# A change to a kernel

A Trainium2 kernel in Tile for eight cores. Each change is traced through the code before it is run; then its result is given, and at the end why.

## The inputs

From the reference program:

~~~python
kernel_name = 'mk_adj_preln_d1_adj_r2_38cd06'
_drawn_inputs = setup_float32
def setup_float32(seed: int=0):
    np.random.seed(seed)
    _w = jnp.asarray
    def _rec_inputs():
        import jax
        import jax.numpy as jnp
        _gk = jax.random.key(0)
        x = 7.22e-05 + 1 * jax.random.normal(jax.random.fold_in(_gk, 1), (128, 128, 512), jnp.float32)
        _a = jax.random.bernoulli(jax.random.fold_in(_gk, 2), 0.03125, (128, 128, 128))
        _a = jnp.logical_or(_a, jnp.swapaxes(_a, -1, -2))
        _a = jnp.logical_or(_a, jnp.eye(128, dtype=bool))
        _af = _a.astype(jnp.float32)
        _af = _af * jax.random.uniform(jax.random.fold_in(_gk, 3), (128, 128, 128), jnp.float32, 0.05, 4.42607)
        adj = _af
        return (x, adj)
    x, adj = _rec_inputs()
    def _L0_gnn_setup():
        import jax, jax.numpy as jnp
        import numpy as np
        NUM_HEADS = 16
        key = jax.random.key(0)
        ks = jax.random.split(key, 7)
        B, N, D = (16, 256, 512)
        return {'x': jax.random.normal(ks[0], (B, N, D), dtype=jnp.float32), 'spatial_encoding': jax.random.normal(ks[1], (B, N, N), dtype=jnp.float32), 'edge_encoding': jax.random.normal(ks[2], (B, N, N), dtype=jnp.float32), 'Wq': jax.random.normal(ks[3], (D, D), dtype=jnp.float32) * D ** (-0.5), 'Wk': jax.random.normal(ks[4], (D, D), dtype=jnp.float32) * D ** (-0.5), 'Wv': jax.random.normal(ks[5], (D, D), dtype=jnp.float32) * D ** (-0.5), 'Wo': jax.random.normal(ks[6], (D, D), dtype=jnp.float32) * D ** (-0.5)}
    _L0_gnn_all = _L0_gnn_setup()
    _L0_gnn_in = {k: v for k, v in _L0_gnn_all.items() if k in ('Wq', 'Wk', 'Wv', 'Wo')}
    del _L0_gnn_all
    return {'x': x, 'adj': adj, 'L0_gnn_Wq': _L0_gnn_in['Wq'], 'L0_gnn_Wk': _L0_gnn_in['Wk'], 'L0_gnn_Wv': _L0_gnn_in['Wv'], 'L0_gnn_Wo': _L0_gnn_in['Wo']}
def setup_float32(seed=0):
    import zlib
    import numpy as np
    out = dict(_drawn_inputs(seed))
    spreads = {}
    factors = {'L0_gnn_Wq': 2.917, 'L0_gnn_Wk': 2.876}
    for name, (base, spread) in spreads.items():
        noise = np.random.default_rng([zlib.crc32(name.encode()), seed]).standard_normal(out[name].shape)
        drawn = base * np.exp(spread * noise) if base else spread * noise
        out[name] = jnp.asarray(drawn.astype(out[name].dtype))
    for name, factor in factors.items():
        out[name] = (out[name] * factor).astype(out[name].dtype)
    return out
def setup_inputs():
    return {k: jnp.asarray(v).astype(jnp.bfloat16) for k, v in setup_float32(0).items()}
~~~

## The kernel

This version passes the check below.

~~~python
import concourse.bass as bass
import concourse.tile as tile
from concourse import mybir
from concourse.libnrt import PhysicalAddress, get_dma_mask_from_physical, logical_to_physical_core_id
from concourse.masks import make_identity
BF = mybir.dt.bfloat16
F32 = mybir.dt.float32
ALU = mybir.AluOpType
ACT = mybir.ActivationFunctionType
AX = mybir.AxisListType
ENG = mybir.EngineType
NB = 16
GB = 4
D = 512
CH = 2
ND = 8
NCH = NB // CH
SCALE = D ** -0.5
EPS = 1e-5
def input_shard_spec():
    ax = ("core_a", "core_b", "hbm")
    return {"x": (ax, None, None), "adj": (ax, None, None)}
def rank0_route(arm):
    rank = arm.logical % 8
    dst_phys = logical_to_physical_core_id(arm.logical - rank, arm.node_id_4)
    pa = PhysicalAddress.from_phys(dst_phys, node_id=arm.node_id_4)
    mask = get_dma_mask_from_physical(arm.pa.phys, dst_phys)
    return rank, pa, mask
def inbound(arm):
    total = 0
    base = arm.logical - arm.logical % 8
    for r in range(1, 8):
        src = logical_to_physical_core_id(base + r, arm.node_id_4)
        total += bin(get_dma_mask_from_physical(src, arm.pa.phys)).count("1")
    return total
def kernel(tc: tile.TileContext, ins: dict, outs: list) -> None:
    nc = tc.nc
    x, adj, out = ins["x"], ins["adj"], outs[0]
    W = [ins["L0_gnn_Wq"], ins["L0_gnn_Wk"], ins["L0_gnn_Wv"], ins["L0_gnn_Wo"]]
    with (
        tc.sbuf_pool(name="const", bufs=1) as cp,
        tc.sbuf_pool(name="big", bufs=1) as bp,
        tc.sbuf_pool(name="work", bufs=2) as wp,
        tc.psum_pool(name="psc", bufs=1) as psc,
        tc.psum_pool(name="ppj", bufs=2) as ppj,
        tc.psum_pool(name="pav", bufs=1) as pav,
    ):
        recv = bp.tile([128, 7, NB - ND, D], BF, name="recv")
        rdram = nc.dram_tensor("rdram", [7, ND, 128, D], BF)
        x_sb = [bp.tile([128, GB, D], BF, name=f"x{g}") for g in range(NB // GB)]
        adjR = [bp.tile([128, GB, 4, 128], BF, name=f"adj{g}") for g in range(NB // GB)]
        y_sb = [bp.tile([128, CH, D], BF, name=f"y{c}") for c in range(NCH)]
        nc.scalar.preload_act_table_set("natural_log_exp_and_others")
        ident = cp.tile([128, 128], BF, name="ident")
        make_identity(nc, ident[:])
        red = cp.tile([128, 32], F32, name="red")
        nc.vector.tensor_reduce(red[:], ident[:].rearrange("p (r i) -> p i r", r=4), axis=AX.X, op=ALU.add)
        i2r = cp.tile([128, 32], BF, name="i2r")
        nc.vector.tensor_scalar(i2r[:], red[:], 2.0, None, op0=ALU.mult)
        ones = cp.tile([128, 32], BF, name="ones")
        nc.vector.memset(ones[:], 1.0)
        mhalf = cp.tile([128, 1], F32, name="mhalf")
        nc.vector.memset(mhalf[:], -0.5)
        def landing(r, c):
            lo = c * CH
            if lo < ND:
                return rdram[r - 1, lo:lo + CH].rearrange("b p d -> p b d")
            return recv[:, r - 1, lo - ND:lo - ND + CH]
        def load_x(g):
            nc.sync.dma_start(out=x_sb[g][:], in_=x[g * GB:(g + 1) * GB].rearrange("b p d -> p b d"))
        def load_adj(g):
            for r in range(4):
                for bb in range(GB):
                    nc.sync.dma_start(out=adjR[g][32 * r:32 * r + 32, bb], in_=adj[g * GB + bb].rearrange("(q j) k -> j q k", q=4))
        w_sb = []
        load_x(0)
        for i in range(4):
            t = wp.tile([128, 4, D], BF, name=f"w{i}", tag="w", bufs=2)
            nc.sync.dma_start(out=t[:], in_=W[i].rearrange("(o p) d -> p o d", p=128))
            w_sb.append(t)
        load_adj(0)
        for g in range(1, NB // GB):
            load_x(g)
            load_adj(g)
        wT = [cp.tile([128, 4, D], BF, name=f"wT{i}") for i in range(4)]
        def prep_w(i):
            t = wT[i]
            for ic in range(4):
                ps = ppj.tile([128, D], BF, name="wtp", tag="pj")
                for o in range(4):
                    nc.tensor.transpose(ps[:, o * 128:(o + 1) * 128], w_sb[i][:, o, ic * 128:(ic + 1) * 128], ident[:])
                if ic % 2:
                    nc.scalar.copy(t[:, ic], ps[:])
                else:
                    nc.vector.tensor_copy(t[:, ic], ps[:])
        wqT, wkT, wvT, woT = wT
        NG = NB // GB
        hTs, qTs, kTs, vs = {}, {}, {}, {}
        def ln_hT(g, bb):
            if bb == 0:
                hTs[g] = wp.tile([128, 4, GB * 128], BF, name="hT")
            xb = x_sb[g][:, bb]
            st = wp.tile([128, 6], F32, name="st", bufs=4)
            nc.vector.bn_stats(st[:], xb)
            mv = wp.tile([128, 2], F32, name="mv", bufs=4)
            nc.vector.bn_aggr(mv[:], st[:])
            ve = wp.tile([128, 1], F32, name="ve", bufs=4)
            nc.gpsimd.tensor_scalar(ve[:], mv[:, 1:2], EPS, None, op0=ALU.add)
            rs = wp.tile([128, 1], F32, name="rs", bufs=4)
            nc.gpsimd.tensor_tensor(rs[:], ve[:], mhalf[:], op=ALU.pow)
            hn = wp.tile([128, D], BF, name="hn", bufs=3)
            nc.vector.tensor_scalar(hn[:], xb, mv[:, 0:1], rs[:], op0=ALU.subtract, op1=ALU.mult)
            ps = ppj.tile([128, 4, 128], BF, name="hTp", tag="pj")
            for ic in range(4):
                nc.tensor.transpose(ps[:, ic], hn[:, ic * 128:(ic + 1) * 128], ident[:])
            nc.vector.tensor_scalar(hTs[g][:, :, bb * 128:(bb + 1) * 128], ps[:], 0.0, None, op0=ALU.max)
        def qk(g, o):
            if o == 0:
                qTs[g] = wp.tile([128, 4, GB * 128], BF, name="qT")
                kTs[g] = wp.tile([128, 4, GB * 128], BF, name="kT")
            for w, dst, sc in ((wqT, qTs[g], SCALE), (wkT, kTs[g], 1.0)):
                ps = ppj.tile([128, 512], F32, name="qkp", tag="pj")
                for ic in range(4):
                    nc.tensor.matmul(ps[:], w[:, ic, o * 128:(o + 1) * 128], hTs[g][:, ic], start=ic == 0, stop=ic == 3)
                nc.scalar.mul(dst[:, o], ps[:], sc)
        def vproj(g, bb):
            if bb == 0:
                vs[g] = wp.tile([128, GB, D], BF, name="v")
            ps = ppj.tile([128, 512], F32, name="vp", tag="pj")
            for ic in range(4):
                nc.tensor.matmul(ps[:], hTs[g][:, ic, bb * 128:(bb + 1) * 128], wvT[:, ic], start=ic == 0, stop=ic == 3)
            nc.vector.tensor_copy(vs[g][:, bb], ps[:])
        Ps = {}
        oTs = {}
        def scores(b):
            g, bb = divmod(b, GB)
            cs = slice(bb * 128, (bb + 1) * 128)
            qT, kT = qTs[g], kTs[g]
            T = psc.tile([128, 4, 4, 128], F32, name="T", tag="sc")
            for q in range(4):
                for r in range(4):
                    p = slice(32 * r, 32 * r + 32)
                    nc.tensor.matmul(T[:, r, :, 32 * q:32 * q + 32], adjR[g][p, bb, q], i2r[p, :].unsqueeze(1).to_broadcast([32, 4, 32]),
                                     start=q == 0, stop=False, tile_position=(32 * r, 0), skip_group_check=True)
            for o in range(4):
                for r in range(4):
                    p = slice(32 * r, 32 * r + 32)
                    nc.tensor.matmul(T[:, r, o], kT[p, o, cs], qT[p, o, cs], start=False, stop=o == 3,
                                     tile_position=(32 * r, 0), skip_group_check=True)
            P = wp.tile([128, 4, 4, 128], BF, name="P")
            for r in range(4):
                nc.scalar.activation(P[:, r], T[:, r], ACT.Exp)
            Ps[b] = P
        def av(b):
            g, bb = divmod(b, GB)
            P, v = Ps.pop(b), vs[g]
            O = pav.tile([128, 4, 128], F32, name="O", tag="O")
            Z = pav.tile([128, 4, 128], F32, name="Z", tag="Z")
            for r in range(4):
                nc.tensor.matmul(Z[32 * r:32 * r + 32], ones[:], P[:, r], start=True, stop=True, tile_position=(0, 32 * r))
            for o in range(4):
                for r in range(4):
                    h = 4 * o + r
                    nc.tensor.matmul(O[32 * r:32 * r + 32, o], v[:, bb, 32 * h:32 * h + 32], P[:, r, o], start=True, stop=True,
                                     tile_position=(0, 32 * r), skip_group_check=True)
            lz = wp.tile([128, 4, 128], F32, name="lz")
            nc.scalar.activation(lz[:], Z[:], ACT.Ln)
            rz = wp.tile([128, 4, 128], F32, name="rz")
            nc.scalar.activation(rz[:], lz[:], ACT.Exp, scale=-1.0)
            oT = wp.tile([128, 4, 128], BF, name="oT", bufs=3)
            nc.vector.tensor_tensor(oT[:], rz[:], O[:], op=ALU.mult)
            oTs[b] = oT
        def outproj(b):
            g, bb = divmod(b, GB)
            oT = oTs.pop(b)
            yp = ppj.tile([128, 512], F32, name="yp", tag="pj")
            for ic in range(4):
                nc.tensor.matmul(yp[:], oT[:, ic], woT[:, ic], start=ic == 0, stop=ic == 3)
            nc.vector.tensor_tensor(y_sb[b // CH][:, b % CH], yp[:], x_sb[g][:, bb], op=ALU.add)
        def send(cc, c):
            for arm in tc.SwitchCoreId([ENG.Pool, ENG.SP], n=128):
                rank, pa, mask = rank0_route(arm)
                if rank == 0:
                    cc.wait_entry_barrier(synchronizes=[])
                    nc.sync.dma_start(out=out[c * CH:(c + 1) * CH].rearrange("b p d -> p b d"), in_=y_sb[c][:])
                    cc.wait_inc(cc.sems[c], inbound(arm), acquire=[landing(r, c) for r in range(1, 8)])
                    for r in range(1, 8):
                        lo = r * NB + c * CH
                        nc.sync.dma_start(out=out[lo:lo + CH].rearrange("b p d -> p b d"), in_=landing(r, c))
                else:
                    cc.remote_dma(landing(rank, c), y_sb[c][:], remote_sem=cc.sems[c],
                                  pid=pa.pnc, routing_id=pa.rid, dma_engine_mask=mask)
        with tc.collective(replica_groups=[list(range(8))], shared_outs=[recv[:], rdram[:]], sems=NCH) as cc:
            prep_w(0)
            for bb in range(GB):
                ln_hT(0, bb)
            for i in range(1, 4):
                prep_w(i)
            for o in range(4):
                qk(0, o)
            for bb in range(GB):
                vproj(0, bb)
            for bb in range(GB):
                ln_hT(1, bb)
            for b in range(NB):
                g, bb = divmod(b, GB)
                scores(b)
                if g + 1 < NG:
                    qk(g + 1, bb)
                    vproj(g + 1, bb)
                av(b)
                if g + 2 < NG:
                    ln_hT(g + 2, bb)
                if b >= 1:
                    outproj(b - 1)
                    if (b - 1) % CH == CH - 1:
                        send(cc, (b - 1) // CH)
            outproj(NB - 1)
            send(cc, NCH - 1)
~~~

## The check

Each version is built for the chip and then run in the instruction-level simulator with its race detector on. The run must end, and the outputs must be finite and agree with the reference within bounds. A version can fail by a data race, a semaphore race, a deadlock, NaN or inf, wrong values, a read of memory that it has not written, or a refusal by the build. The simulator fills memory that was never written with NaN and refuses most reads of bytes that still belong to an earlier tile. Tile gives a tile its slot at its first write; tiles of one tag take their slots in the order in which the code first writes them, while other ready work may be reordered; a deadlock over slots is found when the kernel is built.

## Change 1, to the kernel above

~~~diff
--- before.py
+++ after.py
@@ -1,10 +1,12 @@
 import concourse.bass as bass
 import concourse.tile as tile
 from concourse import mybir
+from concourse.dve_ops import TENSOR_TENSOR_REDUCE_ADD_MAX
 from concourse.libnrt import PhysicalAddress, get_dma_mask_from_physical, logical_to_physical_core_id
 from concourse.masks import make_identity
 BF = mybir.dt.bfloat16
 F32 = mybir.dt.float32
+I32 = mybir.dt.int32
 ALU = mybir.AluOpType
 ACT = mybir.ActivationFunctionType
 AX = mybir.AxisListType
@@ -12,9 +14,10 @@
 NB = 16
 GB = 4
 D = 512
-CH = 2
-ND = 8
-NCH = NB // CH
+CHUNKS = [(0, 4), (4, 8), (8, 12), (12, 14), (14, 15), (15, 16)]
+NCH = len(CHUNKS)
+ND = 12
+BIG = 2.0 ** 58
 SCALE = D ** -0.5
 EPS = 1e-5
 def input_shard_spec():
@@ -49,7 +52,8 @@
         rdram = nc.dram_tensor("rdram", [7, ND, 128, D], BF)
         x_sb = [bp.tile([128, GB, D], BF, name=f"x{g}") for g in range(NB // GB)]
         adjR = [bp.tile([128, GB, 4, 128], BF, name=f"adj{g}") for g in range(NB // GB)]
-        y_sb = [bp.tile([128, CH, D], BF, name=f"y{c}") for c in range(NCH)]
+        y_sb = [bp.tile([128, hi - lo, D], BF, name=f"y{c}") for c, (lo, hi) in enumerate(CHUNKS)]
+        chunk_of = {b: c for c, (lo, hi) in enumerate(CHUNKS) for b in range(lo, hi)}
         nc.scalar.preload_act_table_set("natural_log_exp_and_others")
         ident = cp.tile([128, 128], BF, name="ident")
         make_identity(nc, ident[:])
@@ -57,15 +61,30 @@
         nc.vector.tensor_reduce(red[:], ident[:].rearrange("p (r i) -> p i r", r=4), axis=AX.X, op=ALU.add)
         i2r = cp.tile([128, 32], BF, name="i2r")
         nc.vector.tensor_scalar(i2r[:], red[:], 2.0, None, op0=ALU.mult)
+        red2 = cp.tile([128, 4], F32, name="red2")
+        nc.vector.tensor_tensor(red2[:], red[:, 0:4], red[:, 4:8], op=ALU.add)
+        sel = cp.tile([128, 4, 128], BF, name="sel")
+        nc.vector.tensor_scalar(sel[:], red2[:].unsqueeze(2).to_broadcast([128, 4, 128]), -1.0, None, op0=ALU.mult)
+        mpad = cp.tile([128, 4, 32], BF, name="mpad")
+        nc.vector.memset(mpad[:], 0.0)
+        tiny = cp.tile([128, 1], F32, name="tiny")
+        nc.vector.memset(tiny[:], 2.0 ** -62)
+        adjn = cp.tile([128, NB, 128], BF, name="adjn")
+        az = cp.tile([128, NB], F32, name="az")
+        flags = [cp.tile([128, hi - lo], F32, name=f"flag{c}") for c, (lo, hi) in enumerate(CHUNKS)]
         ones = cp.tile([128, 32], BF, name="ones")
         nc.vector.memset(ones[:], 1.0)
         mhalf = cp.tile([128, 1], F32, name="mhalf")
         nc.vector.memset(mhalf[:], -0.5)
+        mx, mn, ab, zr, sh = [cp.tile([128, 4, 4], F32, name=n) for n in ("mx", "mn", "ab", "zr", "sh")]
+        mT = cp.tile([128, 128], BF, name="mT")
+        oTx = cp.tile([128, 4, 128], BF, name="oTx")
+        Px = cp.tile([128, 4, 4, 128], BF, name="Px")
         def landing(r, c):
-            lo = c * CH
+            lo, hi = CHUNKS[c]
             if lo < ND:
-                return rdram[r - 1, lo:lo + CH].rearrange("b p d -> p b d")
-            return recv[:, r - 1, lo - ND:lo - ND + CH]
+                return rdram[r - 1, lo:hi].rearrange("b p d -> p b d")
+            return recv[:, r - 1, lo - ND:hi - ND]
         def load_x(g):
             nc.sync.dma_start(out=x_sb[g][:], in_=x[g * GB:(g + 1) * GB].rearrange("b p d -> p b d"))
         def load_adj(g):
@@ -79,9 +98,13 @@
             nc.sync.dma_start(out=t[:], in_=W[i].rearrange("(o p) d -> p o d", p=128))
             w_sb.append(t)
         load_adj(0)
+        nc.sync.dma_start(out=adjn[:], in_=adj.rearrange("b q k -> q b k"))
         for g in range(1, NB // GB):
             load_x(g)
             load_adj(g)
+        amax = cp.tile([128, NB], F32, name="amax")
+        nc.vector.tensor_reduce(amax[:], adjn[:], axis=AX.X, op=ALU.max, apply_absolute_value=True)
+        nc.vector.tensor_scalar(az[:], amax[:], 0.0, None, op0=ALU.is_equal)
         wT = [cp.tile([128, 4, D], BF, name=f"wT{i}") for i in range(4)]
         def prep_w(i):
             t = wT[i]
@@ -116,8 +139,8 @@
             nc.vector.tensor_scalar(hTs[g][:, :, bb * 128:(bb + 1) * 128], ps[:], 0.0, None, op0=ALU.max)
         def qk(g, o):
             if o == 0:
-                qTs[g] = wp.tile([128, 4, GB * 128], BF, name="qT")
-                kTs[g] = wp.tile([128, 4, GB * 128], BF, name="kT")
+                qTs[g] = wp.tile([128, 4, GB * 128], BF, name="qT", bufs=3)
+                kTs[g] = wp.tile([128, 4, GB * 128], BF, name="kT", bufs=3)
             for w, dst, sc in ((wqT, qTs[g], SCALE), (wkT, kTs[g], 1.0)):
                 ps = ppj.tile([128, 512], F32, name="qkp", tag="pj")
                 for ic in range(4):
@@ -125,35 +148,34 @@
                 nc.scalar.mul(dst[:, o], ps[:], sc)
         def vproj(g, bb):
             if bb == 0:
-                vs[g] = wp.tile([128, GB, D], BF, name="v")
+                vs[g] = wp.tile([128, GB, D], BF, name="v", bufs=3)
             ps = ppj.tile([128, 512], F32, name="vp", tag="pj")
             for ic in range(4):
                 nc.tensor.matmul(ps[:], hTs[g][:, ic, bb * 128:(bb + 1) * 128], wvT[:, ic], start=ic == 0, stop=ic == 3)
             nc.vector.tensor_copy(vs[g][:, bb], ps[:])
         Ps = {}
         oTs = {}
-        def scores(b):
+        def bias_qk_T(b, T):
             g, bb = divmod(b, GB)
             cs = slice(bb * 128, (bb + 1) * 128)
-            qT, kT = qTs[g], kTs[g]
-            T = psc.tile([128, 4, 4, 128], F32, name="T", tag="sc")
             for q in range(4):
                 for r in range(4):
                     p = slice(32 * r, 32 * r + 32)
                     nc.tensor.matmul(T[:, r, :, 32 * q:32 * q + 32], adjR[g][p, bb, q], i2r[p, :].unsqueeze(1).to_broadcast([32, 4, 32]),
                                      start=q == 0, stop=False, tile_position=(32 * r, 0), skip_group_check=True)
-            for o in range(4):
-                for r in range(4):
-                    p = slice(32 * r, 32 * r + 32)
-                    nc.tensor.matmul(T[:, r, o], kT[p, o, cs], qT[p, o, cs], start=False, stop=o == 3,
-                                     tile_position=(32 * r, 0), skip_group_check=True)
-            P = wp.tile([128, 4, 4, 128], BF, name="P")
+            return [(o, r, kTs[g][32 * r:32 * r + 32, o, cs], qTs[g][32 * r:32 * r + 32, o, cs]) for o in range(4) for r in range(4)]
+        def exp_scores(T, P):
             for r in range(4):
                 nc.scalar.activation(P[:, r], T[:, r], ACT.Exp)
-            Ps[b] = P
-        def av(b):
+            return P
+        def scores(b):
+            T = psc.tile([128, 4, 4, 128], F32, name="T", tag="sc")
+            for o, r, k, q in bias_qk_T(b, T):
+                nc.tensor.matmul(T[:, r, o], k, q, start=False, stop=o == 3, tile_position=(32 * r, 0), skip_group_check=True)
+            Ps[b] = exp_scores(T, wp.tile([128, 4, 4, 128], BF, name="P"))
+        def weighted(b, P, oT, flag):
             g, bb = divmod(b, GB)
-            P, v = Ps.pop(b), vs[g]
+            v = vs[g]
             O = pav.tile([128, 4, 128], F32, name="O", tag="O")
             Z = pav.tile([128, 4, 128], F32, name="Z", tag="Z")
             for r in range(4):
@@ -163,30 +185,88 @@
                     h = 4 * o + r
                     nc.tensor.matmul(O[32 * r:32 * r + 32, o], v[:, bb, 32 * h:32 * h + 32], P[:, r, o], start=True, stop=True,
                                      tile_position=(0, 32 * r), skip_group_check=True)
-            lz = wp.tile([128, 4, 128], F32, name="lz")
-            nc.scalar.activation(lz[:], Z[:], ACT.Ln)
-            rz = wp.tile([128, 4, 128], F32, name="rz")
+            lz = wp.tile([128, 512], F32, name="lz")
+            nc.scalar.activation(lz[:], Z[:].rearrange("p o q -> p (o q)"), ACT.Ln, bias=tiny[:])
+            rz = wp.tile([128, 512], F32, name="rz")
             nc.scalar.activation(rz[:], lz[:], ACT.Exp, scale=-1.0)
+            nc.vector.tensor_tensor(oT[:].rearrange("p o q -> p (o q)"), rz[:], O[:].rearrange("p o q -> p (o q)"), op=ALU.mult)
+            if flag is not None:
+                junk = wp.tile([128, 512], BF, name="junk")
+                nc.vector.custom_op(TENSOR_TENSOR_REDUCE_ADD_MAX, out=junk[:], in0=Z[:].rearrange("p o q -> p (o q)"), in1=rz[:],
+                                    s0=0.0, s1=1.0, accum_out=flag)
+        def av(b):
+            c = chunk_of[b]
             oT = wp.tile([128, 4, 128], BF, name="oT", bufs=3)
-            nc.vector.tensor_tensor(oT[:], rz[:], O[:], op=ALU.mult)
+            i = b - CHUNKS[c][0]
+            weighted(b, Ps.pop(b), oT, flags[c][:, i:i + 1])
             oTs[b] = oT
-        def outproj(b):
+        def project_out(b, oT):
             g, bb = divmod(b, GB)
-            oT = oTs.pop(b)
+            c = chunk_of[b]
             yp = ppj.tile([128, 512], F32, name="yp", tag="pj")
             for ic in range(4):
                 nc.tensor.matmul(yp[:], oT[:, ic], woT[:, ic], start=ic == 0, stop=ic == 3)
-            nc.vector.tensor_tensor(y_sb[b // CH][:, b % CH], yp[:], x_sb[g][:, bb], op=ALU.add)
+            nc.vector.tensor_tensor(y_sb[c][:, b - CHUNKS[c][0]], yp[:], x_sb[g][:, bb], op=ALU.add)
+        def outproj(b):
+            project_out(b, oTs.pop(b))
+        def exact_softmax(b):
+            g, bb = divmod(b, GB)
+            cs = slice(bb * 128, (bb + 1) * 128)
+            S = psc.tile([128, 4, 4, 128], F32, name="S", tag="sc")
+            for c in range(4):
+                for r in range(4):
+                    p = slice(32 * r, 32 * r + 32)
+                    nc.tensor.matmul(S[32 * c:32 * c + 32, r], i2r[p, :], adjR[g][p, bb, c].unsqueeze(1).to_broadcast([32, 4, 128]),
+                                     start=True, stop=False, tile_position=(32 * r, 32 * c), skip_group_check=True)
+            for o in range(4):
+                for r in range(4):
+                    p = slice(32 * r, 32 * r + 32)
+                    nc.tensor.matmul(S[:, r, o], qTs[g][p, o, cs], kTs[g][p, o, cs], start=False, stop=o == 3,
+                                     tile_position=(32 * r, 0), skip_group_check=True)
+            nc.vector.tensor_reduce(mx[:], S[:], axis=AX.X, op=ALU.max)
+            nc.vector.tensor_reduce(mn[:], S[:], axis=AX.X, op=ALU.min)
+            nc.vector.scalar_tensor_tensor(ab[:], mn[:], -1.0, mx[:], op0=ALU.mult, op1=ALU.max)
+            nc.vector.tensor_scalar(zr[:], ab[:], 0.0, 30000.0, op0=ALU.is_equal, op1=ALU.mult)
+            nc.vector.tensor_tensor(sh[:], zr[:], mx[:], op=ALU.add)
+            nc.vector.tensor_copy(mpad[:, :, 0:4], sh[:])
+            nc.vector.tensor_tensor(mpad[:, :, 4:8], sh[:], mpad[:, :, 0:4], op=ALU.subtract)
+            mt = ppj.tile([128, 128], BF, name="mtp", tag="pj")
+            nc.tensor.transpose(mt[:], mpad[:].rearrange("p r i -> p (r i)"), ident[:])
+            nc.vector.tensor_copy(mT[:], mt[:])
+            T = psc.tile([128, 4, 4, 128], F32, name="T", tag="sc")
+            for o, r, k, q in bias_qk_T(b, T):
+                nc.tensor.matmul(T[:, r, o], k, q, start=False, stop=False, tile_position=(32 * r, 0), skip_group_check=True)
+            for o in range(4):
+                for r in range(4):
+                    p = slice(32 * r, 32 * r + 32)
+                    nc.tensor.matmul(T[:, r, o], sel[p, o], mT[p, :], start=False, stop=o == 3,
+                                     tile_position=(32 * r, 0), skip_group_check=True)
+            weighted(b, exp_scores(T, Px), oTx, None)
+            project_out(b, oTx)
+        def guard(c):
+            lo, hi = CHUNKS[c]
+            n = hi - lo
+            bad = wp.tile([128, n], BF, name="bad", bufs=1)
+            nc.vector.scalar_tensor_tensor(bad[:], flags[c][:], BIG, az[:, lo:hi], op0=ALU.is_gt, op1=ALU.max)
+            cnt = ppj.tile([1, 1], F32, name="cnt", tag="pj")
+            for i in range(n):
+                nc.tensor.matmul(cnt[:], ones[:, 0:1], bad[:, i:i + 1], start=i == 0, stop=i == n - 1)
+            cnti = wp.tile([1, 1], I32, name="cnti", bufs=1)
+            nc.vector.tensor_copy(cnti[:], cnt[:])
+            val = nc.values_load(cnti[:], engines=(ENG.PE, ENG.Activation, ENG.DVE), min_val=0, max_val=128 * NB)
+            with tc.If(val > 0):
+                for b in range(lo, hi):
+                    exact_softmax(b)
         def send(cc, c):
+            lo, hi = CHUNKS[c]
             for arm in tc.SwitchCoreId([ENG.Pool, ENG.SP], n=128):
                 rank, pa, mask = rank0_route(arm)
                 if rank == 0:
                     cc.wait_entry_barrier(synchronizes=[])
-                    nc.sync.dma_start(out=out[c * CH:(c + 1) * CH].rearrange("b p d -> p b d"), in_=y_sb[c][:])
+                    nc.sync.dma_start(out=out[lo:hi].rearrange("b p d -> p b d"), in_=y_sb[c][:])
                     cc.wait_inc(cc.sems[c], inbound(arm), acquire=[landing(r, c) for r in range(1, 8)])
                     for r in range(1, 8):
-                        lo = r * NB + c * CH
-                        nc.sync.dma_start(out=out[lo:lo + CH].rearrange("b p d -> p b d"), in_=landing(r, c))
+                        nc.sync.dma_start(out=out[r * NB + lo:r * NB + hi].rearrange("b p d -> p b d"), in_=landing(r, c))
                 else:
                     cc.remote_dma(landing(rank, c), y_sb[c][:], remote_sem=cc.sems[c],
                                   pid=pa.pnc, routing_id=pa.rid, dma_engine_mask=mask)
@@ -213,7 +293,9 @@
                     ln_hT(g + 2, bb)
                 if b >= 1:
                     outproj(b - 1)
-                    if (b - 1) % CH == CH - 1:
-                        send(cc, (b - 1) // CH)
+                    if b == CHUNKS[chunk_of[b - 1]][1]:
+                        guard(chunk_of[b - 1])
+                        send(cc, chunk_of[b - 1])
             outproj(NB - 1)
+            guard(NCH - 1)
             send(cc, NCH - 1)
~~~

### Trace

1. Hunks in order.
- Imports: a custom DVE op, and `I32`.
- Constants: `CHUNKS` with six entries, `NCH = 6`, `ND = 12`, `BIG = 2**58`. `rdram` becomes [7,12,128,512] and `recv` [128,7,4,512].
- `y_sb`: widths 4, 4, 4, 2, 1, 1.
- New const tiles `red2`, `sel`, `mpad`, `tiny`, `adjn`, `az`, `flags`, `mx..sh`, `mT`, `oTx`, `Px`, `amax`.
- `landing` indexes by `CHUNKS`.
- New load of `adjn`, then `amax` and `az` on VectorE.
- `qT`, `kT`, `v` get bufs=3.
- `scores` is split. `weighted` adds a Ln bias and a custom op writing `junk` and a flag column.
- `exact_softmax`: tiles `S` and `T` (tag sc), `mtp` (tag pj).
- `guard`: `bad`, `cnt` (tag pj), `cnti`, `values_load`, `tc.If`.
- `send` and the main loop go by chunk.

2. Does SBUF still hold it? big: recv 28672, x 16384, adjR 16384, y 16384, giving 77824. work: w 8192, hT 8192, qT/kT/v 36864, hn 3072, P 8192, oT 3072, lz 4096, rz 4096, junk 2048, giving 77824 plus small tiles. const: wT 16384, adjn 4096, Px 4096, sel and oTx 2048, the rest under 2 KiB, giving about 28 KiB. The sum is near 181 KiB, against about 208 KiB usable. PSUM: sc takes 8192 bytes (4 banks), pj 2, O 1, Z 1, giving 8. `S` shares sc, `cnt` and `mtp` share pj, so still 8.

3. Chunk indexing. b=4: `chunk_of[3]`=0, hi=4, so guard(0) and send(0). b=8 and b=12 likewise. b=14: chunk 3. b=15: `chunk_of[14]`=4, hi=15, so chunk 4. After the loop comes chunk 5. Middle trip b=6: hi=8, nothing. Each of six semaphores is used once. Landing: chunks 0, 1, 2 have lo<12 and hi≤12, so `rdram[.., 0:4]`, `4:8`, `8:12`. Chunks 3, 4, 5 give recv 0:2, 2:3, 3:4 of 4. No chunk straddles ND. The out rows `r*16+lo : r*16+hi` match [128,n,512].

4. Can a wait on `cc.sems[c]` be short or long? `inbound(arm)` sums mask bits over seven senders, and each sends once per chunk with that mask. The sum does not depend on chunk width. The slowest dim of both sides is 128 partitions, also for n=1. The count stands.

5. Do q, k, v survive until the guard? Before guard(0) at b=4, `qk(2,0)` has allocated `qTs[2]`: groups 0, 1, 2 fill three slots. At b=8, `qk(3,0)` takes group 0's slot, whose last reader is guard(0) at b=4, already written. guard(1) reads group 1, and live groups are 1, 2, 3. guard(2) reads group 2. With the old two slots group 0 would be lost; bufs=3 closes it.

6. Could the load of `adjn` and the early VectorE reduction make a slot cycle? w2 needs w0's slot, freed by prep_w(0)'s transposes. Those need pj slots freed partly by VectorE copies. In written order `amax` precedes them and waits on `adjn`, which is written after w2 on SP. Kept literally, that order would be a cycle. But `adjn` and `adj0` are not of tag "w" and wait on no slot, so they are ready work that may pass w2, and prep_w's copies do not depend on `amax`. Same-tag first writes keep written order. The two orders that would close the cycle are not forced.

7. Custom op: in0 is Z in PSUM, in1 is `rz` in SBUF. One PSUM tensor input is within the Trainium skill's PSUM rule. Output `junk` bf16 and accumulator F32 go to SBUF. `flags[c][:, i:i+1]`: b=13 gives c=3, i=1 of 2; b=15 gives c=5, i=0 of 1. All columns of a chunk are written by av(b) before guard reads them, since guard follows outproj(hi-1). ScalarE reads Z for Ln before `rz` exists, and the custom op reads `rz`, so ScalarE and VectorE reads of bank Z are ordered. The body of the op is not printed. By name it takes add then max; under add the value is Z + 1/Z.

8. Values on the main path. Ln bias 2^-62 leaves Z unchanged for ordinary Z. Score size: h has mean square 0.5; q variance about 0.5·2.917² = 4.25, k about 4.14; 32 terms over 22.6 give a spread near 1. Bias is at most 2·4.43 = 8.9. Z is then far below 2^58 and above 2^-58. `az` marks rows whose absolute maximum is 0; the identity is or'd in and weights are at least 0.05, so each diagonal is nonzero and az=0. `bad` is 0, the count is 0, and the branch is not taken.

9. Guard operands. `scalar_tensor_tensor`: two SBUF inputs at partition 0, shapes [128,n]. The matmul `ones[:, 0:1]` with `bad[:, i:i+1]` gives [1,1] F32; start at i=0, stop at n-1, for n=1 both. `cnti` int32 is copied by VectorE and written before `values_load`. Engines PE, Activation, DVE: every instruction in the body is matmul/transpose, `nc.scalar` or `nc.vector`. No Pool or SP instruction stands in it, so no engine enters without the register. The bounds 0 and 2048 contain 0.

10. The body must still build. S bias: lhsT [32,32], rhs [32,4,128] is 512 columns, output `S[32c:32c+32, r]` one bank, position (32r,32c) matching the start partitions. Bank r is touched by row tile r only, so the skill's warning about two row tiles in one bank is met. start=True per quadrant, then q·k adds onto set bits. T: start at q=0 clears the bank's bits on all four quadrants, the bias blocks q=1 to 3 overwrite their own columns, where the bits are clear, q·k then accumulates, `sel` [32,128] with `mT` [32,128] adds the shift. `red2` picks p%32 = o or o+4, where `mpad` holds the high part and the remainder. Transpose output bf16 from bf16 is legal, 128 elements, even.

11. Slots in the body: the sc tile of scores(4) is freed by its Exps, all written earlier. S is freed by the max and min reductions before T is first written. O and Z of av(4) are freed by its custom op and multiply. pj: `cnt` is freed by its copy. `bad` and `cnti`, bufs=1, are freed within each guard. `Px`, `mT`, `oTx` are written before read in each pass. No cycle appears.

12. Is `y_sb` sent too early? `project_out` in the branch writes `y_sb[c]` and `send` follows in program order, so the read depends on both writers. No later instruction writes that chunk.

13. Weighing. Nothing certain is found. The riskiest new read is group 0's q/k/v at guard(0), closed by `bufs=3`. Residual risk lies in unseen builder behaviour for `custom_op`, and for `tc.If` inside a collective. The forecast is that the version runs with the branch untaken and gives matching values.

Verdict before the run: it passes the check (chance of passing: 82 in 100).

### Result

The version passed the check.

## Why change 1 passed

A near version deadlocked:

~~~text
concourse.bass_interp.DeadlockException: Deadlock detected!
Tile oT_1207 (needed by I-1108, BassTileConditionalBlock from kernel.py::261) is waiting for a slot of tag 'oT' (without tag= or offset=, a tile's tag is its name) of pool 'work' (bufs=3); only 1 of that tag's slots is held (by oT_1034), but this control-flow block can't start until as many are free as its body uses.
If the tiles on a line above must be live at the same time, raise bufs= for their tag or give some of them another tag.
Core 0, ins I-1657, BassTileSwitchBlock from kernel.py::266 deadlocked waiting for instruction I-1656, InstTensorTensor from kernel.py::206 to complete in instruction I-1657
[cut]
~~~

From that version to this one (the hunks that bear on the fault; 4 others are left out):

~~~diff
--- before.py
+++ after.py
@@ -77,4 +77,8 @@
         mhalf = cp.tile([128, 1], F32, name="mhalf")
         nc.vector.memset(mhalf[:], -0.5)
+        mx, mn, ab, zr, sh = [cp.tile([128, 4, 4], F32, name=n) for n in ("mx", "mn", "ab", "zr", "sh")]
+        mT = cp.tile([128, 128], BF, name="mT")
+        oTx = cp.tile([128, 4, 128], BF, name="oTx")
+        Px = cp.tile([128, 4, 4, 128], BF, name="Px")
         def landing(r, c):
             lo, hi = CHUNKS[c]
@@ -245,7 +242,6 @@
                     nc.tensor.matmul(T[:, r, o], sel[p, o], mT[p, :], start=False, stop=o == 3,
                                      tile_position=(32 * r, 0), skip_group_check=True)
-            oT = wp.tile([128, 4, 128], BF, name="oT", bufs=3)
-            weighted(b, exp_scores(T), oT, None)
-            project_out(b, oT)
+            weighted(b, exp_scores(T, Px), oTx, None)
+            project_out(b, oTx)
         def guard(c):
             lo, hi = CHUNKS[c]
~~~

The riskiest place is the body of `with tc.If(val > 0)`. The rule, stated by the near version's message, is that a control-flow block "can't start until as many are free as its body uses", even when `val` is 0.

At `b` = 4, `av(4)` writes an `oT` tile whose reader, `outproj(4)`, stands after `guard(0)`. One of three slots is therefore held across the block. The near version took `oT` inside `exact_softmax`, four times in this body, so it needed all three slots and only two could be free. The message shows this: "only 1 of that tag's slots is held (by oT_1034)". Which guard the block belongs to is not printed; likely a four-batch one, since a two-batch body with two free slots would fit.

Here `oTx = cp.tile(...)` stands outside the block under a tag of its own and `weighted(b, exp_scores(T, Px), oTx, None)` uses it, so the body asks for no `oT` slot. Tags the body still uses are free by then: `av(4)` has finished with `O`, `Z`, `lz` and `rz`, the Exps of `scores(4)` with `T`, and the copy to `cnti` with `cnt`. The moves of `P`, `mT` and the statistics tiles are not shown by that run to be needed.

On a chip. No chip run of this version is shown, and a pass in the simulator leaves that open.

The trace in hindsight. The forecast was right. Step 11 came nearest: it released the sc, pj, `O` and `Z` slots before the body. It never mentioned that `oT` of `av(4)` stays held until `outproj(4)`, nor that a block needs its slots before it starts, so the real risk was closed only by noting that `oTx` is written before read. Step 13 ranked the q/k/v slots first instead.

Step 5 is false in "With the old two slots group 0 would be lost": a held slot is not overwritten; `qk(2,0)` would wait on readers written later, a slot deadlock (not run).

Step 7's "Z + 1/Z" is a guess from the op's name, its body being unprinted. The pass settles the builder doubts of step 13 and the cycle of step 6.

To carry over. When a `tc.If` body is added to a pipelined loop, count for each tag the slots its body uses (one for each tile first written there, but at most `bufs`) against `bufs` minus the tiles live across the block, whether or not the branch is taken, where the body itself uses none of those live tiles. The cap matters: the four-batch body here writes eight tiles of tag `sc` into one slot and passes, because none is held across the block. Giving the body a tile with a tag and slot of its own, as `oTx` here, removes the pipelined loop's tag from that count.
